# A change to a kernel

A Trainium2 kernel in raw Bass. Each change is traced through the code before it is run; then its result is given, and at the end why.

## The inputs

From the reference program:

~~~python
kernel_name = 'mk_macaron_d1_jaxref_r8_beb9ea'
_drawn_inputs = setup_inputs
def setup_inputs(seed: int=0):
    np.random.seed(seed)
    _w = jnp.asarray
    def _L0_attn_setup():
        import jax, jax.numpy as jnp
        import numpy as np
        D_MODEL = 128
        N_HEAD = 16
        HEAD_DIM = D_MODEL // N_HEAD
        EPS = 1e-06
        B, T = (4, 128)
        def _eml(x, agg, eps=EPS):
            return jnp.log(jnp.abs(x) + eps) - jnp.log(agg + eps)
        def _split_heads(t):
            b, s, _ = t.shape
            return t.reshape(b, s, N_HEAD, HEAD_DIM).transpose(0, 2, 1, 3)
        key = jax.random.key(seed)
        k0, k1, k2, k3 = jax.random.split(key, 4)
        x = jax.random.normal(k0, (B, T, D_MODEL), dtype=jnp.float32)
        bound = 0.1 / np.sqrt(D_MODEL)
        w_qkv = jax.random.uniform(k1, (3 * D_MODEL, D_MODEL), jnp.float32, -bound, bound)
        w_ky = jax.random.uniform(k2, (D_MODEL, D_MODEL), jnp.float32, -bound, bound)
        w_proj = jax.random.uniform(k3, (D_MODEL, D_MODEL), jnp.float32, -bound, bound)
        return {'x': x, 'w_qkv': w_qkv, 'w_ky': w_ky, 'w_proj': w_proj}
    _L0_attn_in = _L0_attn_setup()
    def _L0_ffn_setup():
        import jax, jax.numpy as jnp
        import numpy as np
        S, N, D, F, E = (256, 8, 128, 512, 8)
        STD = 0.02
        key = jax.random.key(seed)
        ks = jax.random.split(key, 5)
        x = jax.random.normal(ks[0], (S, N, D), dtype=jnp.float32)
        Wg = jax.random.normal(ks[1], (E, D), dtype=jnp.float32) * STD
        W1 = jax.random.normal(ks[2], (E, F, D), dtype=jnp.float32) * STD
        b1 = jnp.zeros((E, F), dtype=jnp.float32)
        W2 = jax.random.normal(ks[3], (E, D, F), dtype=jnp.float32) * STD
        b2 = jnp.zeros((E, D), dtype=jnp.float32)
        return {'x': x, 'Wg': Wg, 'W1': W1, 'b1': b1, 'W2': W2, 'b2': b2}
    _L0_ffn_in = _L0_ffn_setup()
    _d = {'L0_attn_x': _L0_attn_in['x'], 'L0_attn_w_qkv': _L0_attn_in['w_qkv'], 'L0_attn_w_ky': _L0_attn_in['w_ky'], 'L0_attn_w_proj': _L0_attn_in['w_proj'], 'L0_ffn_Wg': _L0_ffn_in['Wg'], 'L0_ffn_W1': _L0_ffn_in['W1'], 'L0_ffn_b1': _L0_ffn_in['b1'], 'L0_ffn_W2': _L0_ffn_in['W2'], 'L0_ffn_b2': _L0_ffn_in['b2']}
    _x0 = _d['L0_attn_x']
    _d['L0_attn_x'] = jax.random.normal(jax.random.fold_in(jax.random.key(seed), 1), (4, 512, 128), dtype=_x0.dtype)
    del _x0
    return _d
def setup_inputs(seed=0):
    import zlib
    import numpy as np
    out = dict(_drawn_inputs(seed))
    spreads = {'L0_ffn_b1': (0.0, 0.8), 'L0_ffn_b2': (0.0, 0.457)}
    factors = {'L0_attn_w_qkv': 8.0,
     'L0_attn_w_ky': 8.0,
     'L0_attn_w_proj': 8.0,
     'L0_ffn_Wg': 2.965,
     'L0_ffn_W1': 5.925,
     'L0_ffn_W2': 5.367}
    for name, (base, spread) in spreads.items():
        noise = np.random.default_rng([zlib.crc32(name.encode()), seed]).standard_normal(out[name].shape)
        drawn = base * np.exp(spread * noise) if base else spread * noise
        out[name] = jnp.asarray(drawn.astype(out[name].dtype))
    for name, factor in factors.items():
        out[name] = (out[name] * factor).astype(out[name].dtype)
    return out
~~~

## The kernel

This version passes the check below. Parts that the changes do not touch are left out, as marked.

~~~python
import numpy as np
import concourse.bass as bass
from concourse import mybir
from contextlib import ExitStack
P = 128
NT = 16
NB, TB = 4, 4
SEQ = TB * P
E, F = 8, 512
FC = F // P
W1_W = F + FC
ROW = P + 1
RING = 4
E_ROWS = NT * P + P
SP_SLOTS, ACT_SLOTS = (0, 1, 4, 5), (2, 3, 6, 7)
NS = NT + E - 1
H, HD = 16, 8
HP = H // 2
TERMS = 3
Q_TERMS = (0, 0, 1, 1, 0, 2, 1, 2)
K_TERMS = (0, 1, 0, 1, 2, 0, 2, 1)
PRODUCTS = len(Q_TERMS)
KROWS = HD * PRODUCTS
EXP_AND_LN = 6
EPS = 1e-6
LN_EPS = 1e-5
SCALE = float(1.0 / np.sqrt(HD))
CLIP = 15.0 / SCALE
MASKED = -3.0e4
STEPS = NB * HP
LAG = HP + 4
SEG_J = ((0,), (3, 1), (2,))
SEG_N = (512, 512, 256)
SEG_MASK = (128, 0, 128)
Y_TILES = (((3, 0),), ((2, 0), (0, 384)), ((1, 0),))
Y_N = (512, 512, 256)
Y_MASK = (0, 128, 256)
Y_EXPS = (2, 6, 8)
QUAD = 32
PJ_BANK = (0, 4)
SLOTS = (slice(0, 2), slice(2, 4), slice(4, 6))
TWO_SLOTS = 7
AV_BANK = 6
QV_BANK = (2, 6)
WEIGH_TILES = (0, 1, 3, 2)
AO_COL = 256
J_OFF = {0: 0, 3: 512, 1: 640, 2: 1024}
HEAD_W = 1280
STACK_DMAS = 16 * PRODUCTS
GROUPS = -(-NS // 4)
A_AT = HP - 1
R_AT = A_AT + 1
Q_AT = R_AT + 1
C_AT = LAG + HP - 1
V_AT = C_AT + 1
N_AT = LAG + HP + 1
T_AT = N_AT + 1
P_AT = T_AT + 1
X_AT = P_AT + 1
END_STEP = (NB - 1) * HP + X_AT + 2
LN_PARTS = ((0, 0, 2), (0, 2, 4), (1, 0, 2), (1, 2, 4), (2, 0, 3), (2, 3, 4))
LN_EARLY = (NB - 1) * HP + N_AT
TURN_EARLY = (NB - 1) * HP + P_AT
ROUTE_TILES = (((0, 8), (8, 16)), ((0, 4), (4, 12), (12, 16)))
SCORE_BANKS, RANK_BANKS = (2, 3, 6), (4, 5, 7)
def part_no(r, i):
    return r * len(ROUTE_TILES[0]) + i + 1
def leaving(v):
    return v - 3 if v % 2 == 1 and 0 <= v - 3 < STEPS else None
def fills_before(s):
    return 3 * min(s, STEPS) + 3 * max(0, min(s - LAG, STEPS))
def a_fill(s, g):
    return fills_before(s) + (2 * g + 1 if s >= LAG else g)
def b_fill(v, g):
    return fills_before(v + LAG) + (2 * g if v + LAG < STEPS else g)
def slot(n):
    return n % 2 if n < 3 * TWO_SLOTS else (3 * TWO_SLOTS + 2 - n) % 3
def ao_fill(v):
    return b_fill(v, 2) if v < STEPS else fills_before(v + LAG)
HEADS_IN = {ao_fill(v): leaving(v) + 2 for v in range(STEPS + 3) if leaving(v) is not None}
def build(nc, x_in, wattn_in, wg_in, w1_in, w2_in, b2_in, out):
    f32, bf16, u32, i32 = mybir.dt.float32, mybir.dt.bfloat16, mybir.dt.uint32, mybir.dt.int32
    ALU, ACT, AX = mybir.AluOpType, mybir.ActivationFunctionType, mybir.AxisListType.X
    ds = bass.ds
    ctx = ExitStack()
    with ctx:
        def sb(name, shape, dt=f32):
            return ctx.enter_context(nc.sbuf_tensor(name, shape, dt))
        def sem(name):
            return ctx.enter_context(nc.semaphore(name))
        X = sb("X", [P, NT, P])
# ... lines 92 to 94 left out
        XN2 = R1[:, 0:2048].rearrange("p (n d) -> p n d", n=NT)
        XNT2 = R1[:, 2048:4096]
        REM = R1[:, 4096:5120].rearrange("p (r n) -> p r n", r=2)
        WB = R1[:, 0:5120].rearrange("p (r n) -> p r n", r=2)
        QP3 = R1[:, 5120:5888].bitcast(bf16).rearrange("p (t n) -> p t n", t=TERMS)
        AOT = R1[:, 5888:6400]
        AO = R1[:, 6400:6976].rearrange("p (i h c) -> p i h c", i=TB, h=H)
        NUM = R1[:, 6976:7488].rearrange("p (i h c) -> p i h c", i=TB, h=H)
        OT = R1[:, 7488:8000]
        QREM = OT
# ... lines 105 to 109 left out
        R2B = R2[:, :].bitcast(bf16).rearrange("p (r t n) -> p r t n", r=3, t=TERMS)
        R3 = sb("R3", [P, 24576])
        stacks = R3[:, :].bitcast(bf16).rearrange("p (s q n) -> p s q n", s=3, q=HP)
        QS, YS, KS = stacks[:, 0], stacks[:, 1], stacks[:, 2]
        XS_ROWS = R3[:, 0:NS * ROW].rearrange("p (s d) -> p s d", s=NS)
        XS = XS_ROWS[:, :, 0:P]
        YO = R3[:, 2968:2968 + NS * P].rearrange("p (s d) -> p s d", s=NS)
# ... lines 117 to 119 left out
        Z = R3[:, 15808:15808 + ROW]
        YG = R3[:, 20480:22528].rearrange("p (n d) -> p n d", n=NT)
        HT = R3[:, 8960:9984].rearrange("p (r n) -> p r n", r=2)
        BS = R3[0:TERMS, 9984:10496].bitcast(bf16)
        BL = R3[0:E, 12544:12672]
        BR = R3[0:E, 12672:12800]
        BT = R3[0:E, 13824:14016].bitcast(bf16).rearrange("p (t n) -> p t n", t=TERMS)
        XT = R3[:, 14784:15808].rearrange("p (r n) -> p r n", r=2)
# ... lines 128 to 146 left out
        QT = sb("QT", [P, NT, P])
        VF = sb("V", [P, NT * H * (HD + 1) + QUAD])
        V = VF[:, 0:NT * H * (HD + 1)].rearrange("p (n h c) -> p n h c", n=NT, h=H)
        QPS = sb("QPS", [P, 2, HP, SEQ], bf16)
        QB = QPS[:, :, :, :].rearrange("p r q n -> p (r q n)")[:, 0:2 * TERMS * 2 * SEQ]\
            .rearrange("p (r t n) -> p r t n", r=2, t=TERMS)
        SP3 = (R2B[:, 0], R2B[:, 1], R2B[:, 2], QB[:, 0], QB[:, 1], R2B[:, 0])
        CL3 = sb("CL3", [P, 2, SEQ])
        CL = [CL3] + [R2[:, 1536 + a:1536 + a + 2 * n].rearrange("p (r n) -> p r n", r=2)
                      for a, n in ((0, 4 * P), (8 * P, 2 * P))]
        WA = sb("WA", [P, 5, P])
        WG = sb("WG", [P, E])
# ... lines 159 to 161 left out
        MA = sb("MA", [P, SEQ + P])
        MB = sb("MB", [P, 5 * P], i32)
# ... lines 164 to 177 left out
        PS = ctx.enter_context(nc.psum_tensor("PS", [P, 8, 512], f32))
        xs_d = nc.dram_tensor("xs_d", (E * E_ROWS, ROW), f32, kind="Internal").ap()
        y_d = nc.dram_tensor("y_d", (NT * P + NS * P, P), f32, kind="Internal").ap()
        bs_d = nc.dram_tensor("bias_terms_d", (TERMS, E * P), bf16, kind="Internal").ap()
# ... lines 182 to 201 left out
        s_xnt = sem("xnt_copied")
# ... lines 203 to 221 left out
        s_hi = sem("first_term_ready")
        s_rem = sem("remainder_ready")
        s_lo = sem("terms_ready")
        s_mid = sem("second_term_ready")
        s_stk = [sem(f"stack_{i}_written") for i in range(6)]
        s_qv = sem("qv_done")
        s_qc = sem("q_copied")
        s_vc = sem("v_copied")
        s_pa = sem("ly_ready")
        s_e = sem("exp_summed")
# ... lines 232 to 239 left out
        s_read = sem("score_slots_read")
# ... lines 241 to 256 left out
        s_pr = sem("attn_projected")
        s_out = sem("output_stored")
        aggf = agg[:, :, :, :].rearrange("p i par s -> p (i par s)")
        UNITS = ((0, 0), (1, 0), (2, 0), (0, 1), (1, 1), (2, 1))
        WCOL = (0, 2, 3)
        def weights(v):
            return (WB[:, 0].rearrange("p (r n) -> p r n", r=2), WB[:, 1].rearrange("p (r n) -> p r n", r=2),
                    R2W)[v % 3]
        def stack_rows(t):
            return slice(t, P, PRODUCTS)
        def half(w):
            return slice(w * 2 * SEQ, (w + 1) * 2 * SEQ)
        def spread(a, axis, n):
            shape = list(a.shape)
            shape[axis] = n
            return a.broadcast_to(shape)
        def ckf(b):
            return ck[:, b % 2, :, :].rearrange("p i h -> p (i h)")
        block = ctx.enter_context(nc.Block())
        def rows_of(terms, term):
            return [t for t in range(len(terms)) if terms[t] == term]
        def load_x(engine, r, slots):
# ... lines 279 to 286 left out
        def pad(engine, r, experts):
            engine.wait_ge(s_z, 3 * (r + 1))
            engine.wait_ge(s_cnt, r + 1)
            for e in experts:
                row = engine.value_load(zrow[0:1, e:e + 1], min_val=0, max_val=E * E_ROWS - P)
                engine.dma_start(xs_d[ds(row, P), :], Z).then_inc(s_zd, 16)
        @block.sync
        def _(sp):
# ... lines 295 to 300 left out
            sp.dma_start(W2, w2_in).then_inc(s_w2, 16)
            sp.dma_start(WA[:, :, :], wattn_in).then_inc(s_wa, 16)
            def load_w1(r, s, k):
                e = sp.value_load(emap[0:1, ds(s, 1)], min_val=0, max_val=E - 1)
                sp.wait_ge(s_h, s + (r * NS - RING + 1))
                sp.dma_start(W1[:, k, :], w1_in[ds(e, 1), :, :].rearrange("o p n -> p (o n)"))\
                    .then_inc(s_w1[k], 16)
            def slots(r):
                pad(sp, r, range(0, E // 2))
                sp.wait_ge(s_pos, r + 1)
                load_x(sp, r, SP_SLOTS)
                if r == 0:
                    sp.wait_ge(s_bt, 1)
                    sp.dma_start(bs_d.rearrange("t (e n) -> e t n", e=E), BT).then_inc(s_bd, 16)
                    sp.wait_ge(s_bd, 16)
                    sp.dma_start(BS, bs_d).then_inc(s_bs, 16)
                with sp.Fori(0, NS // RING - 1) as g:
                    for k in range(RING):
                        load_w1(r, g * RING + (RING + k), k)
                done = (NS // RING - 1) * RING
                for k in range(NS % RING):
                    load_w1(r, done + RING + k, k)
                sp.wait_ge(s_yd, 16 * NS * (r + 1))
                for b in range(NB):
                    sp.dma_start(YG[:, b * TB:(b + 1) * TB, :],
                                 y_d[b * SEQ:(b + 1) * SEQ, :].rearrange("(n p) d -> p n d", p=P))\
                        .then_inc(s_yg[b], 16)
            slots(0)
            for u, (which, w) in enumerate(UNITS):
                if u == 2:
                    sp.wait_ge(s_xr, NT)
                dst = (QS, YS, KS)[which]
                for term, ready in enumerate((s_hi, s_mid, s_lo)):
                    sp.wait_ge(ready, 2 * (u + 1))
                    for t in rows_of(K_TERMS if which else Q_TERMS, term):
                        sp.dma_start(dst[stack_rows(t), :, half(w)], SP3[u][:, term, :])\
                            .then_inc(s_stk[u], 16)
            sp.wait_ge(s_stk[3], STACK_DMAS)
            sp.wait_ge(s_stk[4], STACK_DMAS)
            for b in range(NB):
                if b >= 2:
                    sp.wait_ge(s_pb, 6 * HP * (b - 1))
                for term, ready in enumerate((s_qhi, s_qmid, s_qlo)):
                    sp.wait_ge(ready, b + 1)
                    for t in rows_of(Q_TERMS, term):
                        sp.dma_start(QPS[stack_rows(t), b % 2, :, :], QP3[:, term, :])\
                            .then_inc(s_qps, 16)
            sp.wait_ge(s_pb, 6 * STEPS)
            sp.dma_start(BS, bs_d).then_inc(s_bs, 16)
            sp.wait_ge(s_pr, NB)
            sp.dma_start(W2, w2_in).then_inc(s_w2, 16)
            slots(1)
            for b in range(NB):
                sp.wait_ge(s_xr, NT + NB + TB * (b + 1))
                sp.dma_start(out[b * SEQ:(b + 1) * SEQ, :].rearrange("(n p) d -> p n d", p=P),
                             X[:, b * TB:(b + 1) * TB, :]).then_inc(s_out, 16)
            sp.wait_ge(s_out, 16 * NB)
        @block.gpsimd
        def _(pool):
            def token_numbers():
                pool.memset(Z[:, 0:P], 0.0).then_inc(s_z, 1)
                pool.memset(Z[:, P:ROW], float(2 * (NT + NS) * P)).then_inc(s_z, 1)
                pool.iota(XN1_ROWS[:, :, P], [[P, NT]], base=0, channel_multiplier=1,
                          allow_small_or_imprecise_dtypes=True).then_inc(s_z, 1)
# ... lines 365 to 399 left out
            def scatter(r):
                pool.wait_ge(s_z, 3 * (r + 1))
                for i, (n0, n1) in enumerate(ROUTE_TILES[r]):
                    pool.wait_ge(s_row, part_no(r, i))
                    for n in range(n0, n1):
                        pool.indirect_dma_start(xs_d, bass.IndirectOffsetOnAxis(posx[:, n:n + 1], 0),
                                                XN1_ROWS[:, n, :], None).then_inc(s_sct, 16)
                pool.wait_ge(s_pos, r + 1)
                load_x(pool, r, range(len(SP_SLOTS + ACT_SLOTS), NS))
            def scatter_back(r):
                for s in range(NS):
                    if s % 4 == 0:
                        pool.wait_ge(s_dest, r * GROUPS + s // 4 + 1)
                    pool.wait_ge(s_y, r * NS + s + 1)
                    pool.indirect_dma_start(y_d, bass.IndirectOffsetOnAxis(dest[:, s:s + 1], 0),
                                            YO[:, s, :], None).then_inc(s_yd, 16)
            scatter(0)
            scatter_back(0)
            for u in range(len(UNITS)):
                for c in range(2):
                    m = 2 * u + c
                    if m >= 6:
                        pool.wait_ge(s_rem, m + 1)
                        pool.tensor_copy(SP3[u][:, 1, c * SEQ:(c + 1) * SEQ], REM[:, c, :]).then_inc(s_mid, 1)
                    pool.wait_ge(s_mid, m + 1)
                    pool.tensor_tensor(SP3[u][:, 2, c * SEQ:(c + 1) * SEQ], REM[:, c, :],
                                       SP3[u][:, 1, c * SEQ:(c + 1) * SEQ], ALU.subtract)\
                        .then_inc(s_lo, 1)
            done = [0]
            def link(ins):
                done[0] += 1
                ins.then_inc(s_pool, 1)
                pool.wait_ge(s_pool, done[0])
# ... lines 433 to 457 left out
            def key_counts(b):
                pool.wait_ge(s_ck, b + 1)
                if b:
                    pool.wait_ge(s_num, b)
                den = rt[:, 5, :]
                seen_h = spread(seen[:, :].rearrange("p (n o) -> p n o", o=1), 2, H)
                link(pool.tensor_tensor(den.rearrange("p (i h) -> p i h", i=TB), ck[:, b % 2, :, :],
                                        seen_h, ALU.mult))
                pool.tensor_scalar(den, den, EPS, None, ALU.add).then_inc(s_dpre, 1)
            def scaled_q_terms(b):
                pool.wait_ge(s_qrem, b + 1)
                if b:
                    pool.wait_ge(s_qps, STACK_DMAS * b)
                pool.tensor_copy(QP3[:, 1, :], QREM).then_inc(s_qmid, 1)
                pool.wait_ge(s_qmid, b + 1)
                pool.tensor_tensor(QP3[:, 2, :], QREM, QP3[:, 1, :], ALU.subtract).then_inc(s_qlo, 1)
            def normalise(b):
                aof = AO.rearrange("p i h c -> p (i h) c")
                numf = NUM.rearrange("p i h c -> p (i h) c")
                pool.wait_ge(s_vp, b + 1)
                pool.wait_ge(s_ao, HP * (b + 1))
                link(pool.tensor_tensor(numf, numf, aof[:, :, 0:HD], ALU.add))
                pool.wait_ge(s_drec, b + 1)
                pool.tensor_tensor(numf, numf, spread(rt[:, 5, :].rearrange("p (n o) -> p n o", o=1),
                                                      2, HD), ALU.mult).then_inc(s_num, 1)
# ... lines 483 to 493 left out
                        key_counts(b)
                    if at == N_AT:
                        normalise(b)
            pool.wait_ge(s_pa, TB * STEPS)
            token_numbers()
            scatter(1)
            scatter_back(1)
        @block.scalar
        def _(act):
            def tables(number):
                act.add_instruction(mybir.InstLoadActFuncSet(
                    name=nc.get_next_instruction_name(), act_func_set_id=number,
                    engine=mybir.EngineType.Activation, ins=[], outs=[]))
            def deviations(part):
                _, b0, b1 = LN_PARTS[part]
                act.wait_ge(s_var, part + 1)
                act.activation(lnt[:, 1, b0 * TB:b1 * TB], lnt[:, 0, b0 * TB:b1 * TB], ACT.Sqrt)\
                    .then_inc(s_std, 1)
            def copy_xnt(k, b0, b1, xnt):
                for g in range(b0, b1):
                    act.wait_ge(s_tp, NB * k + g + 1)
                    act.activation(xnt[:, g * SEQ:(g + 1) * SEQ], PS[:, g % 2, :], ACT.Copy)\
                        .then_inc(s_xnt, 1)
            def gelu(r, s, k):
                act.wait_ge(s_up, s + (r * NS + 1))
# ... lines 519 to 525 left out
            def ffn(r):
                act.wait_ge(s_sh, part_no(r, len(ROUTE_TILES[r]) - 1))
                act.activation(ex, sh, ACT.Exp).then_inc(s_ex, 1)
                pad(act, r, range(E // 2, E))
                act.wait_ge(s_pos, r + 1)
                if r:
                    act.wait_ge(s_pr, NB)
                for k in range(RING):
                    e = act.value_load(emap[0:1, k:k + 1], min_val=0, max_val=E - 1)
                    act.dma_start(W1[:, k, :], w1_in[ds(e, 1), :, :].rearrange("o p n -> p (o n)"))\
                        .then_inc(s_w1[k], 16)
                load_x(act, r, ACT_SLOTS)
                for k in range(RING):
                    gelu(r, k, k)
                with act.Fori(1, NS // RING) as g:
                    for k in range(RING):
                        gelu(r, g * RING + k, k)
                for s in range(NS // RING * RING, NS):
                    gelu(r, s, s % RING)
# ... lines 545 to 549 left out
            def first_term(m):
                u, c = m // 2, m % 2
                act.wait_ge(s_pj, m + 1)
                if u == 5:
                    act.wait_ge(s_stk[0], STACK_DMAS)
                act.activation(SP3[u][:, 0, c * SEQ:(c + 1) * SEQ], PS[:, PJ_BANK[m // 6] + c, :],
                               ACT.Copy)\
                    .then_inc(s_hi, 1)
            def second_term(m):
                u, c = m // 2, m % 2
                act.wait_ge(s_rem, m + 1)
                act.activation(SP3[u][:, 1, c * SEQ:(c + 1) * SEQ], REM[:, c, :], ACT.Copy)\
                    .then_inc(s_mid, 1)
            def q_rows(t):
                act.wait_ge(s_qv, t + 1)
                act.activation(QT[:, 2 * t:2 * t + 2, :],
                               PS[:, QV_BANK[t // 4] + t % 2, :]
                               .rearrange("p (n c) -> p n c", n=2)[:, :, 0:P],
                               ACT.Copy).then_inc(s_qc, 1)
            deviations(2)
            copy_xnt(1, 0, 2, XNT2)
            for m in range(7):
                if m < 6:
                    first_term(m)
                if m:
                    second_term(m - 1)
            for t in range(4):
                q_rows(t)
            deviations(3)
            copy_xnt(1, 2, 4, XNT2)
            def after(s):
                if s < 6:
                    first_term(6 + s)
                if s < 4:
                    q_rows(4 + s)
                for b in range(NB):
                    if s == b * HP + T_AT:
                        act.wait_ge(s_ot, b + 1)
                        act.wait_ge(s_qlo, min(b + 2, NB))
                        act.activation(OT, PS[:, 7, :], ACT.Copy).then_inc(s_otc, 1)
            def exponentials(s, g):
                act.wait_ge(s_read, a_fill(s, g) + 1)
# ... lines 592 to 597 left out
            def logs(v, part):
                act.wait_ge(s_read, b_fill(v, (0, 2)[part]) + 1)
                w = weights(v)[:, :, (0, SEQ)[part]:(SEQ, HEAD_W)[part]]
                act.activation(w, w, ACT.Ln, bias=1.0, scale=1.0).then_inc(s_ln, 1)
            def av_out(v):
                act.wait_ge(s_av, TB * (v // 2 + 1))
                if v:
                    act.wait_ge(s_aotp, v // 2)
                act.activation(AOT, PS[:, AV_BANK, :], ACT.Copy).then_inc(s_aot, 1)
            tables(EXP_AND_LN)
            for s in range(END_STEP):
# ... lines 609 to 633 left out
        def _(dve):
            done = [0]
            def mark(ins, times=1):
                done[0] += times
                ins.then_inc(s_dve, 1)
            def settle():
                dve.wait_ge(s_dve, done[0])
            def link(ins):
                mark(ins)
                settle()
            def moments(b):
                for n in range(b * TB, (b + 1) * TB):
                    mark(dve.bn_stats(stats[:, n, :], X[:, n, :]))
                settle()
                for n in range(b * TB, (b + 1) * TB):
                    mark(dve.bn_aggr(mv[:, n, :], stats[:, n, :]))
            def layer_norm(part, xn):
                _, b0, b1 = LN_PARTS[part]
                var, std, inv, tmp = (lnt[:, j, b0 * TB:b1 * TB] for j in range(4))
                settle()
                dve.tensor_scalar(var, mv[:, b0 * TB:b1 * TB, 1], LN_EPS, None, ALU.add)\
                    .then_inc(s_var, 1)
                dve.wait_ge(s_std, part + 1)
                link(dve.reciprocal(inv, std))
                link(dve.tensor_tensor(tmp, inv, inv, ALU.mult))
                link(dve.tensor_tensor(tmp, tmp, var, ALU.mult))
                link(dve.tensor_scalar(tmp, tmp, -0.5, 1.5, ALU.mult, ALU.add))
                link(dve.tensor_tensor(inv, inv, tmp, ALU.mult))
                for n in range(b0 * TB, b1 * TB):
                    dve.tensor_scalar(xn[:, n, :], X[:, n, :], mv[:, n, 0:1], lnt[:, 2, n:n + 1],
                                      ALU.subtract, ALU.mult).then_inc(s_xn, 1)
            def over_n(a, k=NT):
                return spread(a.rearrange("p (o e) -> p o e", o=1), 1, k)
            def over_e(a, k=E):
                return spread(a.rearrange("p (n o) -> p n o", o=1), 2, k)
# ... lines 669 to 673 left out
                def of_part(bank):
                    return PS[:, bank, n0 * E:n1 * E].rearrange("p (n e) -> p n e", n=n)
# ... lines 676 to 726 left out
            def slot_out(r, s):
                dve.wait_ge(s_dn, s + (r * NS + 1))
                dve.tensor_copy(YO[:, ds(s, 1), :], PS[:, ds((s & 1) + 6, 1), 0:P]).then_inc(s_y, 1)
# ... lines 730 to 738 left out
            def ffn(r):
                route(r, len(ROUTE_TILES[r]) - 1)
                slot_map(r)
                if r == 0:
                    constants()
                copy_xt(r, 0, 4)
                with dve.Fori(0, GROUPS - 2) as g:
                    copy_xt(r, g + 1, 4)
                    for k in range(4):
                        slot_out(r, g * 4 + k)
                copy_xt(r, GROUPS - 1, NS - 4 * (GROUPS - 1))
                for s in range(4 * (GROUPS - 2), NS):
                    slot_out(r, s)
            def residual(r, b):
                dve.wait_ge(s_yg[b], 16 * (r + 1))
                for n in range(b * TB, (b + 1) * TB):
                    dve.scalar_tensor_tensor(out=X[:, n, :], in0=YG[:, n, :],
                                             scalar=coef[:, n:n + 1], in1=X[:, n, :],
                                             op0=ALU.mult, op1=ALU.add).then_inc(s_xr, 1)
                if r == 0:
                    dve.wait_ge(s_xr, TB * (b + 1))
                    moments(b)
# ... lines 761 to 767 left out
            def remainder(m):
                u, c = m // 2, m % 2
                dve.wait_ge(s_hi, m + 1)
                if m >= 2:
                    dve.wait_ge(s_lo, m - 1)
                dve.tensor_tensor(REM[:, c, :], PS[:, PJ_BANK[m // 6] + c, :], SP3[u][:, 0, c * SEQ:(c + 1) * SEQ],
                                  ALU.subtract).then_inc(s_rem, 1)
            def v_rows(t):
                dve.wait_ge(s_qc, t + 1)
                for k in range(2):
                    dve.tensor_copy(V[:, 2 * t + k, :, 0:HD],
                                    PS[:, QV_BANK[t // 4] + t % 2, k * 2 * P + P:(k + 1) * 2 * P].rearrange(
                                        "p (h c) -> p h c", h=H)).then_inc(s_vc, 1)
            residual(0, 0)
            residual(0, 1)
            layer_norm(2, XN2)
            residual(0, 2)
            remainder(0)
            remainder(1)
            residual(0, 3)
            for m in range(2, 6):
                remainder(m)
            for t in range(4):
                v_rows(t)
            layer_norm(3, XN2)
            def clip_scores(s, g):
                n = Y_N[g]
                dve.wait_ge(s_pa, 6 * s + 2 * (g + 1))
                if s:
                    dve.wait_ge(s_e, 8 * (s - 1) + Y_EXPS[g])
                mask = MA[:, Y_MASK[g]:Y_MASK[g] + n].rearrange("p (o n) -> p o n", o=1)
                dve.scalar_tensor_tensor(
                    out=CL[g][:, :, :], in0=PS[:, SLOTS[slot(a_fill(s, g))], 0:n], scalar=-CLIP,
                    in1=spread(mask, 1, 2), op0=ALU.max, op1=ALU.min).then_inc(s_read, 1)
            def abs_scores(v, g):
                n, at = SEG_N[g], 512 * g
                dve.wait_ge(s_pb, 6 * v + 2 * (g + 1))
                if v == 2 and g == 0:
                    dve.wait_ge(s_stk[2], STACK_DMAS)
                    dve.wait_ge(s_stk[5], STACK_DMAS)
                elif v >= 3:
                    dve.wait_ge(s_av, TB * ((v - 3) // 2) + (1, 3, 4)[g])
                mask = MB[:, SEG_MASK[g]:SEG_MASK[g] + n].rearrange("p (o n) -> p o n", o=1)
# ... lines 811 to 832 left out
            def scaled_q_terms(b):
                dve.wait_ge(s_qt, b + 1)
                if b:
                    dve.wait_ge(s_qps, STACK_DMAS * b)
                dve.tensor_copy(QP3[:, 0, :], PS[:, 7, :]).then_inc(s_qhi, 1)
                dve.wait_ge(s_qhi, b + 1)
                dve.tensor_tensor(QREM, PS[:, 7, :], QP3[:, 0, :], ALU.subtract).then_inc(s_qrem, 1)
            def after(s):
                if 1 <= s < 7:
                    remainder(5 + s)
                if 1 <= s < 5:
                    v_rows(3 + s)
                for b in range(NB):
                    at = s - b * HP
                    if at == R_AT:
                        dve.wait_ge(s_apre, b + 1)
                        dve.reciprocal(rt[:, 0:2, :], rt[:, 0:2, :]).then_inc(s_arec, 1)
                    if at == Q_AT:
                        scaled_q_terms(b)
                    if at == V_AT:
                        v_prefix(b)
                    if at == N_AT:
                        dve.wait_ge(s_dpre, b + 1)
                        dve.wait_ge(s_ao, HP * (b + 1))
                        den = rt[:, 5, :]
                        link(dve.tensor_tensor(den, den, AO.rearrange("p i h c -> p (i h) c")[:, :, HD],
                                               ALU.add))
                        dve.reciprocal(den, den).then_inc(s_drec, 1)
                    if at == X_AT:
                        dve.wait_ge(s_pr, b + 1)
                        xb = X[:, b * TB:(b + 1) * TB, :]
                        dve.tensor_tensor(xb, PS[:, 7, :].rearrange("p (n d) -> p n d", n=TB), xb,
                                          ALU.add).then_inc(s_xr, 1)
                        dve.wait_ge(s_xr, NT + b + 1)
                        moments(b)
            dve.wait_ge(s_stk[1], STACK_DMAS)
            for s in range(END_STEP):
                v = s - LAG
                if v == 0:
                    dve.wait_ge(s_lo, 12)
                for g in range(3):
                    if 0 <= v < STEPS:
# ... lines 875 to 889 left out
        def _(pe):
            def layer_norm(part, xn):
                k, b0, b1 = LN_PARTS[part]
                for g in range(b0, b1):
                    pe.wait_ge(s_xn, NT * k + TB * (g + 1))
                    if g >= 2:
                        pe.wait_ge(s_xnt, NB * k + g - 1)
                    for j in range(TB):
                        last = pe.transpose(PS[:, g % 2, j * P:(j + 1) * P], xn[:, g * TB + j, :],
                                            ident[:, :])
                    last.then_inc(s_tp, 1)
            def gate(r, i, n0, n1):
                for n in range(n0, n1):
                    if n % TB == 0:
                        pe.wait_ge(s_xnt, 2 * NB * r + n // TB + 1)
                    last = pe.matmul(PS[:, SCORE_BANKS[i], n * E:(n + 1) * E], XNT1[:, n * P:(n + 1) * P],
                                     WG[:, :], start=True, stop=True)
                if n1 == ROUTE_TILES[r][i][1]:
                    last.then_inc(s_sc, 1)
            def ranks(r, i):
                n0, n1 = ROUTE_TILES[r][i]
                end = n1 + (n1 == NT)
                pe.wait_ge(s_oh, part_no(r, i))
                pe.matmul(PS[:, RANK_BANKS[i], n0 * E:end * E], utri[:, :], oh[:, n0:end, :],
                          start=True, stop=False)
                for n in range(end - 1):
                    first = max(n + 1, n0)
                    last = pe.matmul(PS[:, RANK_BANKS[i], first * E:end * E], onesb[:, :],
                                     spread(oh[:, n:n + 1, :], 1, end - first), start=False,
                                     stop=n == end - 2)
                last.then_inc(s_rk, 1)
# ... lines 921 to 953 left out
            def ring_uses(k):
                return len(range(k, NS, RING))
            def ffn(r):
                gate(r, len(ROUTE_TILES[r]) - 1, *ROUTE_TILES[r][-1])
                ranks(r, len(ROUTE_TILES[r]) - 1)
                pe.wait_ge(s_pos, r + 1)
                slot_transposes(r, 0)
                for s in range(NS + 1):
                    if s < NS:
                        up(r, s)
                        if s % 4 == 1 and s // 4 + 1 < GROUPS:
                            slot_transposes(r, s // 4 + 1)
                    if s == 1:
                        pe.wait_ge(s_w2, 16 * (r + 1))
                    if s >= 1:
                        down(r, s - 1)
# ... lines 970 to 974 left out
            ranks(0, 0)
            ffn(0)
            def project(m):
                which, w = UNITS[m // 2]
                if m >= 2:
                    pe.wait_ge(s_hi, m - 1)
                    pe.wait_ge(s_rem, m - 1)
                at = w * 2 * SEQ + (m % 2) * SEQ
                pe.matmul(PS[:, PJ_BANK[m // 6] + m % 2, :], WA[:, WCOL[which], :], XNT2[:, at:at + SEQ],
                          start=True, stop=True).then_inc(s_pj, 1)
            def q_v_rows(t):
                if t >= 2:
                    pe.wait_ge(s_qc, t - 1)
                    pe.wait_ge(s_vc, 2 * (t - 1))
                for k in range(2):
                    n = 2 * t + k
                    last = pe.matmul(PS[:, QV_BANK[t // 4] + t % 2, k * 2 * P:(k + 1) * 2 * P],
                                     XNT2[:, n * P:(n + 1) * P], WA[:, 0:2, :], start=True, stop=True)
                last.then_inc(s_qv, 1)
            pe.wait_ge(s_wa, 16)
            layer_norm(2, XN2)
            pe.wait_ge(s_xnt, NB + 2)
            for m in range(6):
                project(m)
            for t in range(4):
                q_v_rows(t)
            pe.wait_ge(s_hi, 6)
            pe.wait_ge(s_rem, 6)
            layer_norm(3, XN2)
            pe.wait_ge(s_xnt, 2 * NB)
            def slot_free(n):
                if n == 3 * TWO_SLOTS:
                    pe.wait_ge(s_hi, 12)
                    pe.wait_ge(s_rem, 12)
                elif n >= 2:
                    pe.wait_ge(s_read, n - (1 if n < 3 * TWO_SLOTS else 2))
                    if n - 3 in HEADS_IN:
                        pe.wait_ge(s_ao, HEADS_IN[n - 3])
# ... lines 1013 to 1037 left out
            def weigh(v, piece):
                j = WEIGH_TILES[piece]
                pe.wait_ge(s_ln, 2 * v + (3 if piece == 0 else 4))
                if piece == 0 and v:
                    pe.wait_ge(s_aot, v // 2)
# ... lines 1043 to 1070 left out
                if shift == TB - 1:
                    last.then_inc(s_cv, 1)
            def after(s):
                if s < 6:
                    project(6 + s)
                if s < 4:
                    q_v_rows(4 + s)
                if s == 6:
                    pe.wait_ge(s_rem, 12)
                    pe.wait_ge(s_qc, NT // 2)
                    pe.wait_ge(s_vc, NT)
                for b in range(NB):
                    at = s - b * HP
                    if at == Q_AT:
                        pe.wait_ge(s_qsc, TB * (b + 1))
                        if b >= 2:
                            pe.wait_ge(s_xr, NT + b - 1)
                        for i in range(TB):
                            last = pe.transpose(PS[:, 7, i * P:(i + 1) * P], QT[:, b * TB + i, :],
                                                ident[:, :])
                        last.then_inc(s_qt, 1)
                    if at == T_AT:
                        pe.wait_ge(s_num, b + 1)
                        for i in range(TB):
                            last = pe.transpose(PS[:, 7, i * P:(i + 1) * P],
                                                NUM[:, i, :, :].rearrange("p h c -> p (h c)"), ident[:, :])
                        last.then_inc(s_ot, 1)
                    if at == P_AT:
                        pe.wait_ge(s_otc, b + 1)
                        for i in range(TB):
                            last = pe.matmul(PS[:, 7, i * P:(i + 1) * P], OT[:, i * P:(i + 1) * P],
                                             WA[:, 4, :], start=True, stop=True)
                        last.then_inc(s_pr, 1)
            pe.wait_ge(s_qc, 4)
            pe.wait_ge(s_vc, 8)
            for s in range(END_STEP):
                v = s - LAG
                for u, (which, w) in enumerate(UNITS):
                    if (v if which == 2 else s) == w * 2 * HP:
                        pe.wait_ge(s_stk[u], STACK_DMAS)
                if 0 <= v < STEPS and v % HP == 0:
                    pe.wait_ge(s_qps, STACK_DMAS * (v // HP + 1))
                for g in range(3):
                    if g == 2 and leaving(v) is not None:
# ... lines 1115 to 1146 left out
def kernel(L0_attn_x, L0_attn_w_qkv, L0_attn_w_ky, L0_attn_w_proj, L0_ffn_Wg, L0_ffn_W1, L0_ffn_b1,
# ... lines 1148 to 1150 left out
    def c(a):
        return np.ascontiguousarray(a)
    wq, wk, wv = np.split(np.asarray(L0_attn_w_qkv), 3, axis=0)
    def by_channel(w):
        return np.transpose(np.asarray(w).reshape(HP, 2, HD, P), (1, 2, 0, 3)).reshape(P, P).T
    def by_head(w):
        return np.transpose(np.asarray(w).reshape(HP, 2, HD, P), (1, 0, 2, 3)).reshape(P, P).T
# ... lines 1158 to 1169 left out
    args = [nc.dram_tensor(n, a.shape, mybir.dt.from_np(a.dtype), kind="ExternalInput").ap()
            for n, a in arrays.items()]
    out = nc.dram_tensor("out", (NT * P, P), mybir.dt.float32, kind="ExternalOutput").ap()
# ... lines 1173 to 1176 left out
~~~

## The check

Each version is built for the chip and then run in the instruction-level simulator with its race detector on. The run must end, and the outputs must be finite and agree with the reference within bounds. A version can fail by a data race, a semaphore race, a deadlock, NaN or inf, wrong values, a read of memory that it has not written, or a refusal by the build. The simulator fills memory that was never written with NaN and refuses most reads of bytes that still belong to an earlier tile. The race detector takes semaphore waits and drains, with what follows from them, as order. Queue order serves between TensorE's matmuls and transposes, except in the row-tile case below; on another engine it does not order a compute instruction's write after an earlier compute instruction's read, whatever the distance. It also counts as data races, when nothing orders them, two engines on one PSUM bank and 32-partition quadrant, reads included; two matmuls from different row tiles of one tiling mode into one bank and quadrant; and two Pool instructions in which different Q7 cores both read or both write the same 16 partitions, the cores being counted from each operand's start partition. A wait on an engine's compute instruction covers its earlier compute instructions. Most reads of SBUF or PSUM bytes last written under another tensor's name are refused, padding included.

## Change 1, to the kernel above

~~~diff
--- before.py
+++ after.py
@@ -37,11 +37,11 @@
 Y_MASK = (0, 128, 256)
 Y_EXPS = (2, 6, 8)
 QUAD = 32
-PJ_BANK = (0, 4)
+PJ_BANK = 4
 SLOTS = (slice(0, 2), slice(2, 4), slice(4, 6))
-TWO_SLOTS = 7
+TWO_SLOTS = LAG
 AV_BANK = 6
-QV_BANK = (2, 6)
+QV_BANK = 6
 WEIGH_TILES = (0, 1, 3, 2)
 AO_COL = 256
 J_OFF = {0: 0, 3: 512, 1: 640, 2: 1024}
@@ -58,7 +58,10 @@
 P_AT = T_AT + 1
 X_AT = P_AT + 1
 END_STEP = (NB - 1) * HP + X_AT + 2
-LN_PARTS = ((0, 0, 2), (0, 2, 4), (1, 0, 2), (1, 2, 4), (2, 0, 3), (2, 3, 4))
+LN_PARTS = ((0, 0, 2), (0, 2, 4), (1, 0, 1), (1, 1, 4), (2, 0, 3), (2, 3, 4))
+PROJECTIONS = ((0, 0), (1, 0), (0, 1), (1, 1), (2, 0), (2, 1), (0, 2), (0, 3), (1, 2), (1, 3), (2, 2), (2, 3))
+STACKS = ((0, 1), (1, 2), (2, 3), (3, 4), (4, 6), (6, 8), (8, 10), (10, 12))
+FIRST_PROJECTIONS = 2
 LN_EARLY = (NB - 1) * HP + N_AT
 TURN_EARLY = (NB - 1) * HP + P_AT
 ROUTE_TILES = (((0, 8), (8, 16)), ((0, 4), (4, 12), (12, 16)))
@@ -74,7 +77,7 @@
 def b_fill(v, g):
     return fills_before(v + LAG) + (2 * g if v + LAG < STEPS else g)
 def slot(n):
-    return n % 2 if n < 3 * TWO_SLOTS else (3 * TWO_SLOTS + 2 - n) % 3
+    return n % 2 if n < 3 * TWO_SLOTS else (n + 2) % 3
 def ao_fill(v):
     return b_fill(v, 2) if v < STEPS else fills_before(v + LAG)
 HEADS_IN = {ao_fill(v): leaving(v) + 2 for v in range(STEPS + 3) if leaving(v) is not None}
@@ -150,7 +153,7 @@
         QPS = sb("QPS", [P, 2, HP, SEQ], bf16)
         QB = QPS[:, :, :, :].rearrange("p r q n -> p (r q n)")[:, 0:2 * TERMS * 2 * SEQ]\
             .rearrange("p (r t n) -> p r t n", r=2, t=TERMS)
-        SP3 = (R2B[:, 0], R2B[:, 1], R2B[:, 2], QB[:, 0], QB[:, 1], R2B[:, 0])
+        SP3 = (R2B[:, 1], R2B[:, 0], R2B[:, 2], QB[:, 0], QB[:, 1], R2B[:, 0])
         CL3 = sb("CL3", [P, 2, SEQ])
         CL = [CL3] + [R2[:, 1536 + a:1536 + a + 2 * n].rearrange("p (r n) -> p r n", r=2)
                       for a, n in ((0, 4 * P), (8 * P, 2 * P))]
@@ -223,7 +226,7 @@
         s_rem = sem("remainder_ready")
         s_lo = sem("terms_ready")
         s_mid = sem("second_term_ready")
-        s_stk = [sem(f"stack_{i}_written") for i in range(6)]
+        s_stk = [sem(f"stack_{i}_written") for i in range(len(STACKS))]
         s_qv = sem("qv_done")
         s_qc = sem("q_copied")
         s_vc = sem("v_copied")
@@ -257,15 +260,12 @@
         s_pr = sem("attn_projected")
         s_out = sem("output_stored")
         aggf = agg[:, :, :, :].rearrange("p i par s -> p (i par s)")
-        UNITS = ((0, 0), (1, 0), (2, 0), (0, 1), (1, 1), (2, 1))
         WCOL = (0, 2, 3)
         def weights(v):
             return (WB[:, 0].rearrange("p (r n) -> p r n", r=2), WB[:, 1].rearrange("p (r n) -> p r n", r=2),
                     R2W)[v % 3]
         def stack_rows(t):
             return slice(t, P, PRODUCTS)
-        def half(w):
-            return slice(w * 2 * SEQ, (w + 1) * 2 * SEQ)
         def spread(a, axis, n):
             shape = list(a.shape)
             shape[axis] = n
@@ -326,18 +326,22 @@
                                  y_d[b * SEQ:(b + 1) * SEQ, :].rearrange("(n p) d -> p n d", p=P))\
                         .then_inc(s_yg[b], 16)
             slots(0)
-            for u, (which, w) in enumerate(UNITS):
-                if u == 2:
+            def stack(i):
+                m0, m1 = STACKS[i]
+                which, b0 = PROJECTIONS[m0]
+                if which == 2:
                     sp.wait_ge(s_xr, NT)
                 dst = (QS, YS, KS)[which]
                 for term, ready in enumerate((s_hi, s_mid, s_lo)):
-                    sp.wait_ge(ready, 2 * (u + 1))
+                    sp.wait_ge(ready, m1)
                     for t in rows_of(K_TERMS if which else Q_TERMS, term):
-                        sp.dma_start(dst[stack_rows(t), :, half(w)], SP3[u][:, term, :])\
-                            .then_inc(s_stk[u], 16)
-            sp.wait_ge(s_stk[3], STACK_DMAS)
-            sp.wait_ge(s_stk[4], STACK_DMAS)
-            for b in range(NB):
+                        sp.dma_start(dst[stack_rows(t), :, b0 * SEQ:(b0 + m1 - m0) * SEQ],
+                                     SP3[m0 // 2][:, term, m0 % 2 * SEQ:(m0 % 2 + m1 - m0) * SEQ])\
+                            .then_inc(s_stk[i], 16)
+            def scaled_q_stack(b):
+                if b == 0:
+                    sp.wait_ge(s_stk[5], STACK_DMAS)
+                    sp.wait_ge(s_stk[6], STACK_DMAS)
                 if b >= 2:
                     sp.wait_ge(s_pb, 6 * HP * (b - 1))
                 for term, ready in enumerate((s_qhi, s_qmid, s_qlo)):
@@ -345,6 +349,12 @@
                     for t in rows_of(Q_TERMS, term):
                         sp.dma_start(QPS[stack_rows(t), b % 2, :, :], QP3[:, term, :])\
                             .then_inc(s_qps, 16)
+            for i in range(len(STACKS) - 1):
+                stack(i)
+            scaled_q_stack(0)
+            stack(len(STACKS) - 1)
+            for b in range(1, NB):
+                scaled_q_stack(b)
             sp.wait_ge(s_pb, 6 * STEPS)
             sp.dma_start(BS, bs_d).then_inc(s_bs, 16)
             sp.wait_ge(s_pr, NB)
@@ -415,16 +425,15 @@
                                             YO[:, s, :], None).then_inc(s_yd, 16)
             scatter(0)
             scatter_back(0)
-            for u in range(len(UNITS)):
-                for c in range(2):
-                    m = 2 * u + c
-                    if m >= 6:
-                        pool.wait_ge(s_rem, m + 1)
-                        pool.tensor_copy(SP3[u][:, 1, c * SEQ:(c + 1) * SEQ], REM[:, c, :]).then_inc(s_mid, 1)
-                    pool.wait_ge(s_mid, m + 1)
-                    pool.tensor_tensor(SP3[u][:, 2, c * SEQ:(c + 1) * SEQ], REM[:, c, :],
-                                       SP3[u][:, 1, c * SEQ:(c + 1) * SEQ], ALU.subtract)\
-                        .then_inc(s_lo, 1)
+            def last_terms(m):
+                mid, lo = (SP3[m // 2][:, term, m % 2 * SEQ:(m % 2 + 1) * SEQ] for term in (1, 2))
+                if m >= FIRST_PROJECTIONS:
+                    pool.wait_ge(s_rem, m + 1)
+                    pool.tensor_copy(mid, REM[:, m % 2, :]).then_inc(s_mid, 1)
+                pool.wait_ge(s_mid, m + 1)
+                pool.tensor_tensor(lo, REM[:, m % 2, :], mid, ALU.subtract).then_inc(s_lo, 1)
+            for m in range(FIRST_PROJECTIONS):
+                last_terms(m)
             done = [0]
             def link(ins):
                 done[0] += 1
@@ -494,6 +503,9 @@
                         key_counts(b)
                     if at == N_AT:
                         normalise(b)
+                m = s - 1 + FIRST_PROJECTIONS
+                if s and m < len(PROJECTIONS):
+                    last_terms(m)
             pool.wait_ge(s_pa, TB * STEPS)
             token_numbers()
             scatter(1)
@@ -551,9 +563,9 @@
                 u, c = m // 2, m % 2
                 act.wait_ge(s_pj, m + 1)
                 if u == 5:
-                    act.wait_ge(s_stk[0], STACK_DMAS)
-                act.activation(SP3[u][:, 0, c * SEQ:(c + 1) * SEQ], PS[:, PJ_BANK[m // 6] + c, :],
-                               ACT.Copy)\
+                    act.wait_ge(s_stk[2], STACK_DMAS)
+                    act.wait_ge(s_stk[3], STACK_DMAS)
+                act.activation(SP3[u][:, 0, c * SEQ:(c + 1) * SEQ], PS[:, PJ_BANK + c, :], ACT.Copy)\
                     .then_inc(s_hi, 1)
             def second_term(m):
                 u, c = m // 2, m % 2
@@ -563,25 +575,22 @@
             def q_rows(t):
                 act.wait_ge(s_qv, t + 1)
                 act.activation(QT[:, 2 * t:2 * t + 2, :],
-                               PS[:, QV_BANK[t // 4] + t % 2, :]
+                               PS[:, QV_BANK + t % 2, :]
                                .rearrange("p (n c) -> p n c", n=2)[:, :, 0:P],
                                ACT.Copy).then_inc(s_qc, 1)
             deviations(2)
-            copy_xnt(1, 0, 2, XNT2)
-            for m in range(7):
-                if m < 6:
-                    first_term(m)
-                if m:
-                    second_term(m - 1)
-            for t in range(4):
-                q_rows(t)
+            copy_xnt(1, 0, 1, XNT2)
+            for m in range(FIRST_PROJECTIONS):
+                first_term(m)
+            for m in range(FIRST_PROJECTIONS):
+                second_term(m)
             deviations(3)
-            copy_xnt(1, 2, 4, XNT2)
+            copy_xnt(1, 1, 4, XNT2)
             def after(s):
-                if s < 6:
-                    first_term(6 + s)
-                if s < 4:
-                    q_rows(4 + s)
+                if s + FIRST_PROJECTIONS < len(PROJECTIONS):
+                    first_term(s + FIRST_PROJECTIONS)
+                if s < NT // 2:
+                    q_rows(s)
                 for b in range(NB):
                     if s == b * HP + T_AT:
                         act.wait_ge(s_ot, b + 1)
@@ -770,25 +779,21 @@
                 dve.wait_ge(s_hi, m + 1)
                 if m >= 2:
                     dve.wait_ge(s_lo, m - 1)
-                dve.tensor_tensor(REM[:, c, :], PS[:, PJ_BANK[m // 6] + c, :], SP3[u][:, 0, c * SEQ:(c + 1) * SEQ],
+                dve.tensor_tensor(REM[:, c, :], PS[:, PJ_BANK + c, :], SP3[u][:, 0, c * SEQ:(c + 1) * SEQ],
                                   ALU.subtract).then_inc(s_rem, 1)
             def v_rows(t):
                 dve.wait_ge(s_qc, t + 1)
                 for k in range(2):
                     dve.tensor_copy(V[:, 2 * t + k, :, 0:HD],
-                                    PS[:, QV_BANK[t // 4] + t % 2, k * 2 * P + P:(k + 1) * 2 * P].rearrange(
+                                    PS[:, QV_BANK + t % 2, k * 2 * P + P:(k + 1) * 2 * P].rearrange(
                                         "p (h c) -> p h c", h=H)).then_inc(s_vc, 1)
             residual(0, 0)
+            layer_norm(2, XN2)
             residual(0, 1)
-            layer_norm(2, XN2)
+            for m in range(FIRST_PROJECTIONS):
+                remainder(m)
             residual(0, 2)
-            remainder(0)
-            remainder(1)
             residual(0, 3)
-            for m in range(2, 6):
-                remainder(m)
-            for t in range(4):
-                v_rows(t)
             layer_norm(3, XN2)
             def clip_scores(s, g):
                 n = Y_N[g]
@@ -803,8 +808,8 @@
                 n, at = SEG_N[g], 512 * g
                 dve.wait_ge(s_pb, 6 * v + 2 * (g + 1))
                 if v == 2 and g == 0:
-                    dve.wait_ge(s_stk[2], STACK_DMAS)
-                    dve.wait_ge(s_stk[5], STACK_DMAS)
+                    dve.wait_ge(s_stk[4], STACK_DMAS)
+                    dve.wait_ge(s_stk[7], STACK_DMAS)
                 elif v >= 3:
                     dve.wait_ge(s_av, TB * ((v - 3) // 2) + (1, 3, 4)[g])
                 mask = MB[:, SEG_MASK[g]:SEG_MASK[g] + n].rearrange("p (o n) -> p o n", o=1)
@@ -838,10 +843,11 @@
                 dve.wait_ge(s_qhi, b + 1)
                 dve.tensor_tensor(QREM, PS[:, 7, :], QP3[:, 0, :], ALU.subtract).then_inc(s_qrem, 1)
             def after(s):
-                if 1 <= s < 7:
-                    remainder(5 + s)
-                if 1 <= s < 5:
-                    v_rows(3 + s)
+                m = s - 1 + FIRST_PROJECTIONS
+                if s and m < len(PROJECTIONS):
+                    remainder(m)
+                if 1 <= s <= NT // 2:
+                    v_rows(s - 1)
                 for b in range(NB):
                     at = s - b * HP
                     if at == R_AT:
@@ -865,6 +871,7 @@
                                           ALU.add).then_inc(s_xr, 1)
                         dve.wait_ge(s_xr, NT + b + 1)
                         moments(b)
+            dve.wait_ge(s_stk[0], STACK_DMAS)
             dve.wait_ge(s_stk[1], STACK_DMAS)
             for s in range(END_STEP):
                 v = s - LAG
@@ -975,12 +982,11 @@
             ranks(0, 0)
             ffn(0)
             def project(m):
-                which, w = UNITS[m // 2]
+                which, b = PROJECTIONS[m]
                 if m >= 2:
                     pe.wait_ge(s_hi, m - 1)
                     pe.wait_ge(s_rem, m - 1)
-                at = w * 2 * SEQ + (m % 2) * SEQ
-                pe.matmul(PS[:, PJ_BANK[m // 6] + m % 2, :], WA[:, WCOL[which], :], XNT2[:, at:at + SEQ],
+                pe.matmul(PS[:, PJ_BANK + m % 2, :], WA[:, WCOL[which], :], XNT2[:, b * SEQ:(b + 1) * SEQ],
                           start=True, stop=True).then_inc(s_pj, 1)
             def q_v_rows(t):
                 if t >= 2:
@@ -988,18 +994,14 @@
                     pe.wait_ge(s_vc, 2 * (t - 1))
                 for k in range(2):
                     n = 2 * t + k
-                    last = pe.matmul(PS[:, QV_BANK[t // 4] + t % 2, k * 2 * P:(k + 1) * 2 * P],
+                    last = pe.matmul(PS[:, QV_BANK + t % 2, k * 2 * P:(k + 1) * 2 * P],
                                      XNT2[:, n * P:(n + 1) * P], WA[:, 0:2, :], start=True, stop=True)
                 last.then_inc(s_qv, 1)
             pe.wait_ge(s_wa, 16)
             layer_norm(2, XN2)
-            pe.wait_ge(s_xnt, NB + 2)
-            for m in range(6):
+            pe.wait_ge(s_xnt, NB + 1)
+            for m in range(FIRST_PROJECTIONS):
                 project(m)
-            for t in range(4):
-                q_v_rows(t)
-            pe.wait_ge(s_hi, 6)
-            pe.wait_ge(s_rem, 6)
             layer_norm(3, XN2)
             pe.wait_ge(s_xnt, 2 * NB)
             def slot_free(n):
@@ -1071,12 +1073,11 @@
                 if shift == TB - 1:
                     last.then_inc(s_cv, 1)
             def after(s):
-                if s < 6:
-                    project(6 + s)
-                if s < 4:
-                    q_v_rows(4 + s)
-                if s == 6:
-                    pe.wait_ge(s_rem, 12)
+                if s + FIRST_PROJECTIONS < len(PROJECTIONS):
+                    project(s + FIRST_PROJECTIONS)
+                if s < NT // 2:
+                    q_v_rows(s)
+                if s == NT // 2:
                     pe.wait_ge(s_qc, NT // 2)
                     pe.wait_ge(s_vc, NT)
                 for b in range(NB):
@@ -1101,13 +1102,12 @@
                             last = pe.matmul(PS[:, 7, i * P:(i + 1) * P], OT[:, i * P:(i + 1) * P],
                                              WA[:, 4, :], start=True, stop=True)
                         last.then_inc(s_pr, 1)
-            pe.wait_ge(s_qc, 4)
-            pe.wait_ge(s_vc, 8)
             for s in range(END_STEP):
                 v = s - LAG
-                for u, (which, w) in enumerate(UNITS):
-                    if (v if which == 2 else s) == w * 2 * HP:
-                        pe.wait_ge(s_stk[u], STACK_DMAS)
+                for i, (m0, _) in enumerate(STACKS):
+                    which, b = PROJECTIONS[m0]
+                    if (v if which == 2 else s) == b * HP:
+                        pe.wait_ge(s_stk[i], STACK_DMAS)
                 if 0 <= v < STEPS and v % HP == 0:
                     pe.wait_ge(s_qps, STACK_DMAS * (v // HP + 1))
                 for g in range(3):
~~~

### Trace

1. The diff, hunk by hunk.
- Constants: `PJ_BANK = 4`, `QV_BANK = 6`, `TWO_SLOTS = LAG` (7 to 12).
- `LN_PARTS` parts 2 and 3 become blocks 0:1 and 1:4; new `PROJECTIONS`, `STACKS`, `FIRST_PROJECTIONS = 2`.
- `slot(n)`: the three-slot rotation changes direction.
- `SP3`: entries 0 and 1 swap R2B[:,1] and R2B[:,0].
- `s_stk`: 6 semaphores become 8; `UNITS` and `half` go.
- sync: eight stacks, with the last one after `scaled_q_stack(0)`.
- gpsimd: two `last_terms` before the loop, ten inside it.
- scalar: two first terms before the loop; the other first terms and all `q_rows` inside it.
- vector: residuals and layer norm reordered; remainders and `v_rows` in the loop; stack waits renumbered.
- tensor: two projections before the loop, the rest and `q_v_rows` inside; pre-loop waits removed, stack waits regenerated.

2. Slots. LAG = 8 + 4 = 12, so `3 * TWO_SLOTS` = 36 = `fills_before(12)`: the third slot first appears at step 12. Fills 34 and 35 use slots 0 and 1; 36, 37, 38, 39 use 2, 0, 1, 2.
Does fill 37 overwrite an unread slot 0? `pe.wait_ge(s_read, n - 2)` gives 35, so fill 34 is read. Fill 38 waits for 36, covering fill 35 in slot 1. Fill 39 waits for 37, covering fill 36. The new direction matches the handover. For 2 <= n < 36, waiting for n-1 covers fill n-2.

3. `HEADS_IN`. The first leaving v is 3, with `ao_fill(3)` = 3·15 + 3·3 + 4 = 58, well into the period-3 region, so `n - 3` still names the same slot. The last key, v = 33, is fill 192: slot 194 % 3 = 2, and the old formula also gave 2. The bodies of heads_out and scores are left out.

4. Banks 4-5. `project(0)` and `project(1)` now write them before the loop, after the ffn used them as rank banks. Might a reader of ffn(0) remain? PE waits `s_xn` from DVE, which follows DVE's ffn, and `s_xnt >= NB + 1` = 5 from Act, which follows all its gelus. Both orders are by semaphore.
`project(m)` waits for `s_hi` and `s_rem` at m-1, thus both readers of m-2. `remainder(m)` waits `s_hi >= m+1`, so Act and DVE do not read one bank together. Slot 2's first fill, 36, waits `s_hi 12` and `s_rem 12`.

5. Banks 6-7. `q_v_rows(t)` waits for s_qc = t-1 and s_vc = 2(t-1): at t = 2, 1 and 2; at t = 7, 6 and 12. Act and DVE reads are serialised by `dve.wait_ge(s_qc, t + 1)`.
The next users are bank 7 at Q_AT = 9 and bank 6 from v = 2, s = 14. PE's `after(8)` waits s_qc 8 and s_vc 16, ahead of both.
The removed `pe.wait_ge(s_qc, 4)` and `(s_vc, 8)` protected slot 1's banks 2-3, which q_v_rows no longer touches.

6. Banks 0-1 in layer norm. Part 3 lost `s_hi 6` and `s_rem 6`, but projections no longer occupy 0-1. g = 1 writes bank 1; g = 2 waits s_xnt 5, the copy of bank 0; g = 3 waits 6, the copy of bank 1. `pe.wait_ge(s_xnt, 2 * NB)` precedes the score fills.

7. Pre-loop cycle? DVE: residual 0, LN part 2, residual 1, remainders 0 and 1, residuals 2 and 3, LN part 3. Act: deviations(2), copy 0, first terms 0 and 1, second terms 0 and 1, deviations(3), copies 1 to 3. PE transposes block 0, projects 0 and 1, then handles blocks 1 to 3. Block 0's moments come from residual(0,0). Each wait names an earlier item of the other list, and `project` 0 and 1 read only XNT2[:, 0:512]. No cycle.

8. R2 storage. One R2B row is 3·1024 bf16 = 1536 words. CL[1] and CL[2] occupy words 1536:3072, which is R2B[:,1], now SP3[0], holding m = 0 and 1. Can DVE clip over terms a DMA is reading? It waits `s_stk[0]` and `s_stk[1]`, exactly those stacks.
SP3[1] (m = 2, 3) and SP3[5] (m = 10, 11) share R2B[:,0]. Act's `first_term(10)` waits stacks 2 and 3, exactly those readers; Pool's m = 10 follows through s_rem. SP3[2] holds m = 4, 5, stack 4, and SP3[5] is stack 7: the waits moved to 4 and 7 at v = 2. R2W's definition is left out, but these are the same storage rows the old waits protected.

9. QPS storage. SP3[3] is m = 6, 7, stack 5; SP3[4] is m = 8, 9, stack 6. `scaled_q_stack(0)` waits both before overwriting QPS.

10. Stack indices. Stack 3 is m0 = 3: which = 1, b0 = 1, destination columns 512:1024, source SP3[1] columns 512:1024. Stack 4 writes K columns 0:1024 from both halves. Stack 7 writes 1024:2048. Each issues 8 DMAs, 128 counts. PE waits stacks 0, 1 at s = 0; 2, 3 at s = 8; 4 at v = 0; 5, 6 at s = 16; 7 at v = 16. Each batch is covered before its first score.
K stacks overlap YG; `sp.wait_ge(s_xr, NT)` holds them for every residual. The Q and Y stacks lie below word 16384. Their writes follow s_hi, hence the completed ffn, and `s_yd` for the YO readers.

11. Loop counts. PE `after(0)` projects 2, requiring s_hi 1 and s_rem 1, available before the loop. At s = 5, project(7) needs s_rem 6: remainder(5) is DVE `after(4)`. At s = 9, project(11) needs s_rem 10: remainder(9), DVE `after(8)`.
DVE remainder(s+1) needs s_lo = s, from Pool step s-2. The last, remainder(11) at s = 10, needs s_lo 10, from Pool step 8. Pool finishes m = 11 at step 10; DVE's `s_lo 12` at v = 0 protects REM before WB is written at step 12.

12. Could PE's step-8 wait deadlock? It needs v_rows(7) in DVE `after(8)`, the same step. Formerly PE's `after(6)` waited s_rem 12 for remainder(11) in DVE `after(6)`, so same-step waits fit the loop order. Before v_rows(7), DVE needs s_hi 10 (Act step 7) and s_lo 8 (Pool step 6). Neither reaches past PE `after(8)`.

13. SP holds stack 7 behind `scaled_q_stack(0)`. That needs s_qlo 1, from Pool after DVE `after(9)`; remainder(10) there needs s_hi 11 and s_lo 9 (Pool step 7). `first_term(10)` needs only stacks 2 and 3, issued earlier by SP. Stack 7 is then wanted by DVE at s = 14. No wait leads back to it. Part of Pool's step body is left out.

14. `s_mid` has two writers: Act for m = 0, 1, Pool from m = 2. Pool has waited s_mid 2 in `last_terms(1)` before adding, so low thresholds can only be met by Act. REM rewrites wait for s_lo m-1, which follows both readers of m-2.

15. QT and XNT2. QT batch 0 is written at Act steps 0 and 1. By Pool step 7, its s_rem 8 covers DVE's v_rows(4), which waited s_qc 5, so an order exists even where scale_q's own wait is left out. WB overwrites XNT2 from step 12; DVE's remainder(11) and v_rows(7) already follow the final PE reads through s_hi and s_qc.

16. Legality. New Pool operands are SBUF only, as the Trainium skill requires by barring GpSimd from PSUM. Shapes stay [128, 512]; two semaphores are added and no tensor.

17. No fault follows from the printed lines. The riskiest new access is the DVE clip write into CL[1] over SP3[0], closed by `dve.wait_ge(s_stk[0], STACK_DMAS)` and its neighbour; next is the slot handover at fill 36. The residual risk lies in left-out step bodies. The forecast is a pass.

Verdict before the run: it passes the check (chance of passing: 82 in 100).

### Result

The version passed the check. It also gave the right result on a Trainium2 chip.

## Why change 1 passed

A near version failed with a data race:

~~~text
PsumBankConflict: PSUM bank conflict (core 0): PE WRITE(PS) and the earlier DVE READ(PS) both use PSUM bank 2, partitions 0-31, and nothing orders them: the earlier instruction is DVE instruction #286 and engine PE is only synchronized with DVE instructions through #285.
[cut]
~~~

From that version to this one:

~~~diff
--- before.py
+++ after.py
@@ -78,5 +78,5 @@
     return fills_before(v + LAG) + (2 * g if v + LAG < STEPS else g)
 def slot(n):
-    return n % 2 if n < 3 * TWO_SLOTS else (3 * TWO_SLOTS + 2 - n) % 3
+    return n % 2 if n < 3 * TWO_SLOTS else (n + 2) % 3
 def ao_fill(v):
     return b_fill(v, 2) if v < STEPS else fills_before(v + LAG)
~~~

The place most easily broken is the hand-over from two score slots to three. `TWO_SLOTS = LAG` moves it from fill 21 to fill 36, from an odd number to an even one. The code decides it: `pe.wait_ge(s_read, n - (1 if n < 3 * TWO_SLOTS else 2))` makes fill 37 wait for 35 reads, so only fills 0 to 34 are known read.

Fill 34 used slot 0 and fill 35 slot 1. The line `(n + 2) % 3` sends fills 36, 37 and 38 to slots 2, 0 and 1; fill 38 waits for 36 reads.

The near version's `(3 * TWO_SLOTS + 2 - n) % 3` gives 2, 1, 0. Fill 37 then writes slot 1, banks 2 and 3, while the clip of fill 35, `a_fill(11, 2)`, may still read it. The message reports PE writing bank 2 against a DVE read, ordered only through the instruction before; likely #286 is that clip. The PSUM page forbids two engines on one bank and quadrant at once.

In the kernel before the change that formula was safe: fills 19 and 20 used slots 1 and 0, so fill 22 in slot 1 waited for 20 reads, covering fill 19.

The trace in hindsight. Step 2 decided it: it asked whether fill 37 meets an unread slot, counted `s_read` 35 as covering fill 34, and placed fills 36 to 39 in slots 2, 0, 1, 2. The near version's run confirms that this question was the live one. 

Steps 3, 8, 13 and 15 met left-out lines: the score and `heads_out` bodies, the definition of `R2W`, part of the Pool loop, and the wait in `scale_q`. The pass settles those doubts for the simulator, and the chip run gave the right result.

To carry over. When the fill at which a PSUM slot rotation grows is moved, list the slots of the last fills before it and the first after it, and check that each reused slot's last read lies within the count the writer waits for. An odd hand-over and an even one can need opposite rotation directions.
